# A change to a kernel

A Trainium2 kernel in raw Bass. Each change is traced through the code before it is run; then its result is given, and at the end why.

## The inputs

From the reference program:

~~~python
kernel_name = 'mk_gnn_preln_d4_gnn_r64_623f81'
~~~

The reference program's inputs, by name, type and shape:

~~~text
x: float32 [100000, 64]
src: int32 [25000]
dst: int32 [25000]
edge_attr_32: float32 [25000, 32]
edge_weight: float32 [25000]
edge_weight1: float32 [25000, 1]
L0_gnn_W3: float32 [128, 64]
L0_gnn_b3: float32 [128]
L0_gnn_W4: float32 [64, 128]
L0_gnn_b4: float32 [64]
L1_gnn_t: float32 [1]
L2_gnn_u: float32 [16, 1]
L2_gnn_W1: float32 [97, 128]
L2_gnn_b1: float32 [128]
L2_gnn_W2: float32 [128, 64]
L2_gnn_b2: float32 [64]
L3_gnn_W: float32 [64, 128]
L3_gnn_b: float32 [64]
~~~

## The kernel

This version passes the check below. Parts that the changes do not touch are left out, as marked.

~~~python
import concourse.bass as bass
from concourse import mybir
from contextlib import ExitStack
N, C, E = 100000, 64, 25000
HID = 128
ATTR = 32
P = 125
T = E // P
U = 4
CE = U * P
CHUNKS = T // U
PAIRS = CHUNKS // 2
ND = N // P
# ... lines 14 to 19 left out
TW = C + 1
LISTS = 6
LIST_U = {k: 4 if k < 4 else 2 if k < 6 else 1 for k in range(2, LISTS + 1)}
U2 = max(LIST_U.values())
NR = P * 209
# ... lines 25 to 30 stand in the diff
        term.append(term[-1] * k)
    term.reverse()
    c = [1]
# ... lines 34 to 41 left out
    def __init__(self, eng, sem, base=0):
        self.eng, self.sem, self.base, self.n = eng, sem, base, 0
# ... lines 44 to 51 left out
def gnn(nc, x, src_pad, dst_pad, attr, w, w3t, b3, w4t, b4, t_in, u_in, w1, b1, w2, b2, wl3, bl3, ratios, out):
# ... lines 53 to 69 left out
    with ctx:
# ... lines 71 to 73 left out
            def sem(name):
                used.append(nc.alloc_semaphore(name))
                return used[-1]
# ... lines 77 to 83 left out
        sb = lambda name, shape, dt=f32: ctx.enter_context(nc.sbuf_tensor(name, shape, dt))
        two = [ctx.enter_context(nc.psum_tensor(f"banks{i}", [128, 2, 512], f32)) for i in range(4)]
        bank = [two[i // 2][:, i % 2, :] for i in range(8)]
        pool_went_on, pe_went_on = (ctx.enter_context(nc.semaphore(n)) for n in ("pool_went_on", "pe_went_on"))
        ident = sb("ident", [128, 128])
# ... lines 89 to 98 left out
        khl = sb("khl", [P, T, 3])
        place = sb("place", [P, ND])
        pos_f = sb("pos_f", [P, T])
# ... lines 102 to 108 stand in the diff
        b3_sb, b1_sb, b1u, bl3_sb = sb("b3_sb", [HID, 1]), sb("b1_sb", [HID, 1]), sb("b1u", [HID, 1]), sb("bl3_sb", [C, 1])
        b4B, b2B, c0B = sb("b4B", [P, C]), sb("b2B", [P, C]), sb("c0B", [P, C])
        rat = sb("rat", [P, TERMS + 1])
        tB, uB, scale = sb("tB", [P, 1]), sb("uB", [HID, 1]), sb("scale", [P, 1])
        eps = sb("eps", [P, 1])
        one = sb("one", [P, 1])
# ... lines 115 to 119 left out
        def brd(a, n, f=C):
            return a.unsqueeze(2).to_broadcast([P, n, f])
        def rows(a, n):
            return a.unsqueeze(1).to_broadcast([P, n, a.shape[-1]])
        def exists(n, m, k):
            return not isinstance(m, int) or 0 <= 2 * m + k < n
# ... lines 126 to 134 left out
        def ln_centre(dve, link, X, s, xc, n):
            link(dve.tensor_reduce(out=s, in_=X, axis=AX.X, op=ALU.add))
            return dve.scalar_tensor_tensor(out=xc, in0=brd(s, n), scalar=-1.0 / C, in1=X, op0=ALU.mult, op1=ALU.add)
        def ln_square(act, xc, sq):
            return act.activation(sq, xc, ACT.Square)
        def ln_var(dve, sq, v):
            return dve.tensor_reduce(out=v, in_=sq, axis=AX.X, op=ALU.add)
        def ln_std(act, v, sd):
            return act.activation(sd, v, ACT.Sqrt, bias=eps[:, :], scale=1.0 / C)
        def ln_relu(dve, link, sd, rs, xc, h, n):
            link(dve.reciprocal(rs, sd))
            return dve.scalar_tensor_tensor(out=h, in0=xc, scalar=0.0, in1=brd(rs, n), op0=ALU.max, op1=ALU.mult)
        def fwd(pe, ps, X, f, last_sem):
            pe.sem_inc(pe_went_on, 1)
# ... lines 149 to 154 stand in the diff
                ins = pe.transpose(ps[0:P, u * f:(u + 1) * f], S[0:f, u * P:(u + 1) * P], ident[0:f, 0:f])
            ins.then_inc(last_sem, 1)
        r3 = lambda a, n=U: a[:, :].rearrange("p (u f) -> p u f", u=n)
        def prows(ps, f=C):
            return ps[0:P, 0:U * f].rearrange("p (u f) -> p u f", f=f)
        with ExitStack() as st:
# ... lines 161 to 163 left out
            same = sb("same", [T // 2, 2 * P], u8)
# ... lines 165 to 187 left out
            with nc.Block() as block:
                @block.sync
                def _(sp):
                    col = lambda a: a.rearrange("(n o) -> n o", o=1)
                    for dst_sb, a in (
# ... lines 193 to 199 stand in the diff
                            (b3_sb[:, :], col(b3)), (b1_sb[:, :], col(b1)), (bl3_sb[:, :], col(bl3)),
                            (b4B[:, :], b4.partition_broadcast(P)), (b2B[:, :], b2.partition_broadcast(P)),
                            (rat[:, :], ratios.partition_broadcast(P)), (tB[:, :], t_in.partition_broadcast(P)),
                            (uB[:, :], u_in[0, :].partition_broadcast(HID))):
# ... lines 204 to 215 left out
                    sp.wait_ge(same_moved, 32)
                    sp.wait_ge(filled, 16 * (4 + len(lists)))
# ... lines 218 to 224 stand in the diff
                    pool.memset(none[:, :], 0.0).then_inc(none_begun, 1)
                    pool.wait_ge(none_begun, 1)
# ... lines 227 to 229 left out
                    pool.memset(ident[:, :], 0.0).then_inc(built, 1)
# ... lines 231 to 237 left out
                    pool.affine_select(out=ident[:, :], in_=ident[:, :], compare_op=ALU.not_equal, fill=1.0, base=0,
# ... lines 239 to 250 left out
                def _(pe):
                    pe.wait_ge(head_ready, 1)
                    pe.matmul(bank[4][0:P, 0:C], h0[:, :], w2_sb[:, :], start=True, stop=True).then_inc(c0_mm, 1)
# ... lines 254 to 275 left out
                def _(dve):
# ... lines 277 to 285 left out
                    dve.wait_ge(loaded, NLOAD)
# ... lines 287 to 297 left out
                    dve.tensor_scalar(h0[:, :], b1u[:, 0:1].to_broadcast([HID, P]), 0.0, None, ALU.max).then_inc(head_ready, 1)
# ... lines 299 to 357 left out
            with ExitStack() as s2:
                sb, sem, sems = alloc(s2)
                GC = 2 * U
                GN = ND // GC
                UW = T // GN
                ixd, ixs = ([sb(f"{n}{b}", [P, UW], i32) for b in range(2)] for n in ("ixd", "ixs"))
                gvd, gvs = ([sb(f"{n}{b}", [P, UW * NW]) for b in range(2)] for n in ("gvd", "gvs"))
                sentinel = sb("sentinel", [1, 2])
                got, begun, pads, rlink = sems("got"), sem("begun"), sem("pads"), sem("index_link")
# ... lines 367 to 376 stand in the diff
                xb_r, q_r, x1_r, o_r, dl = sem("xb_r"), sem("q_r"), sem("x1_r"), sem("o_r"), [sem(f"dense_link{i}") for i in range(4)]
                rG = lambda a: r3(a, GC)
                node_cols = lambda a, g: a.rearrange("(p c) f -> p c f", p=P)[:, bass.ds(g * GC, GC), :]
                with nc.Block() as block:
                    @block.gpsimd
                    def _(pool):
                        pool.memset(sentinel[:, :], -1.0).then_inc(begun, 1)
                        def turn(m, k):
                            g = 2 * m + k
                            a = (k + 1) % 2
                            if exists(GN, m, k + 1):
                                pool.wait_ge(x_in[a], (m + (k + 1) // 2) * 16 + 16)
                                if exists(GN, m, k - 1):
                                    pool.wait_ge(x1_r, g)
                                pool.sem_inc(pool_went_on, 1)
                                pool.tensor_tensor(out=rG(XB[a]), in0=X[a], in1=rows(b4B[:, :], GC), op=ALU.add).then_inc(xb_r, 1)
                            if exists(GN, m, k - 1):
# ... lines 394 to 396 left out
                                pool.sem_inc(pool_went_on, 1)
                                pool.tensor_tensor(out=rG(XOC[a]), in0=rG(XO[a]), in1=rows(c0B[:, :], GC), op=ALU.add).then_inc(xoc_r, 1)
                                cols = bass.ds((g - 1) * UW, UW)
                                pool.wait_ge(got[a], (m + (k - 1) // 2) * (32 * UW) + 32 * UW)
                                pool.sem_inc(pool_went_on, 1)
# ... lines 402 to 405 left out
                            if exists(GN, m, k + 1):
                                cols = bass.ds((g + 1) * UW, UW)
                                pool.sem_inc(pool_went_on, 1)
                                pool.tensor_copy(ixs[a][:, :], src_i[:, cols])
                                Chain(pool, rlink, g + 1).link(pool.tensor_copy(ixd[a][:, :], dst_i[:, cols]))
                                pool.sem_inc(pool_went_on, 1)
# ... lines 412 to 416 left out
                        pipeline(pool, turn, GN, 1, 1)
                    @block.sync
                    def _(sp):
# ... lines 420 to 423 left out
                        sp.dma_start(X[0], node_cols(x, 0)).then_inc(x_in[0], 16)
                        def turn(m, k):
                            g = 2 * m + k
                            b, q, a = k % 2, m + k // 2, (k - 1) % 2
                            if exists(GN, m, k - 1):
# ... lines 429 to 435 stand in the diff
                                sp.dma_start(node_cols(h1, g - 2), rG(H2[b])).then_inc(h_stored[b], 16)
                                sp.dma_start(node_cols(out, g - 2), rG(O[b])).then_inc(o_stored[b], 16)
                            if exists(GN, m, k + 2):
                                if exists(GN, m, k):
                                    sp.wait_ge(hx_stored[b], q * 16 + 16)
                                    sp.wait_ge(hT_mm, g * 2 + 2)
                                    sp.wait_ge(xb_r, g + 1)
                                sp.dma_start(X[b], node_cols(x, g + 2)).then_inc(x_in[b], 16)
                        pipeline(sp, turn, GN, 2, 2, first=-1)
                        for stored in (q_stored, hx_stored, h_stored, o_stored):
                            for b in range(2):
                                sp.wait_ge(stored[b], 16 * (GN // 2))
                    @block.vector
                    def _(dve):
                        def turn(m, k):
                            g = 2 * m + k
                            b, a = k % 2, (k + 1) % 2
                            if exists(GN, m, k):
                                dve.wait_ge(squared[0], g + 1)
                                ln_var(dve, rG(SQ[0]), v_[0][:, :]).then_inc(var_r[0], 1)
                            if exists(GN, m, k - 2):
                                dve.wait_ge(squared[1], g - 1)
                                ln_var(dve, rG(SQ[1]), v_[1][:, :]).then_inc(var_r[1], 1)
                            if exists(GN, m, k):
                                ch = Chain(dve, dl[0], g * 2)
# ... lines 461 to 467 stand in the diff
                                dve.wait_ge(std_r[1], g - 1)
                                if exists(GN, m, k - 4):
                                    dve.wait_ge(h_stored[b], (m + (k - 4) // 2) * 16 + 16)
                                    dve.wait_ge(o_stored[b], (m + (k - 4) // 2) * 16 + 16)
                                ch.link(ln_relu(dve, ch.link, sd_[1][:, :], rs_[1][:, :], rG(XC[1]), rG(H2[b]), GC))
                                dve.wait_ge(xoc_r, g - 1)
                                dve.tensor_tensor(out=O[b][:, :], in0=H2[b][:, :], in1=XOC[b][:, :], op=ALU.add).then_inc(o_r, 1)
                            if exists(GN, m, k - 1):
                                dve.wait_ge(q_r, g)
                                dve.wait_ge(xb_r, g)
                                if exists(GN, m, k - 3):
                                    dve.wait_ge(xoc_r, g - 2)
                                dve.tensor_tensor(out=XO[a][:, :], in0=XB[a][:, :], in1=Q[a][:, :], op=ALU.add).then_inc(x1_r, 1)
# ... lines 481 to 494 left out
                        pipeline(dve, turn, GN, 1, 2)
                    @block.scalar
                    def _(act):
                        def turn(m, k):
                            if exists(GN, m, k):
                                act.wait_ge(var_r[0], 2 * m + k + 1)
                                ln_std(act, v_[0][:, :], sd_[0][:, :]).then_inc(std_r[0], 1)
                            if exists(GN, m, k - 2):
                                act.wait_ge(var_r[1], 2 * m + k - 1)
                                ln_std(act, v_[1][:, :], sd_[1][:, :]).then_inc(std_r[1], 1)
                            if exists(GN, m, k - 1):
                                b = (k - 1) % 2
                                act.wait_ge(q_mm, 2 * m + k)
                                if exists(GN, m, k - 3):
                                    act.wait_ge(q_stored[b], (m + (k - 3) // 2) * 16 + 16)
                                act.activation(Q[b][:, :], bank[4][0:P, 0:GC * C], ACT.Copy).then_inc(q_r, 1)
# ... lines 511 to 517 stand in the diff
                            if exists(GN, m, k):
                                for h in range(2):
                                    act.wait_ge(z_mm, (2 * m + k) * 2 + h + 1)
                                    act.activation(Z[h][:, :], bank[2 + h][0:HID, 0:CE], ACT.Relu, bias=b3_sb[:, :]).then_inc(z_r, 1)
                            if exists(GN, m, k - 1):
                                act.wait_ge(centred[1], 2 * m + k)
                                ln_square(act, XC[1][:, :], SQ[1][:, :]).then_inc(squared[1], 1)
                        pipeline(act, turn, GN, 1, 2)
                    @block.tensor
                    def _(pe):
                        def turn(m, k):
                            if not exists(GN, m, k):
# ... lines 530 to 546 stand in the diff
                                        in_offset=bass.IndirectOffsetOnAxis(ap=ix[:, u:u + 1], axis=0)).then_inc(sem_, 16)
        def scatter(pool, table, ix, rows_sb, f, sem_, limit=N):
            for u in range(U):
# ... lines 550 to 552 left out
        def list_count(dve, link, n, fits, pairs_f, count, tiles):
# ... lines 554 to 556 left out
            link(dve.tensor_reduce(out=pairs_f, in_=fits, axis=AX.X, op=ALU.add))
# ... lines 558 to 567 left out
        class Sort:
# ... lines 569 to 586 left out
            def one_hots(self, dve, m, k, i):
# ... lines 588 to 605 left out
                dve.sem_inc(self.src_free[i], 1)
# ... lines 607 to 617 left out
            def begin(self, pe):
                if self.first:
                    pe.sem_inc(self.place_added, 1)
# ... lines 621 to 636 left out
            def copy_places(self, act, c, i):
                act.wait_ge(self.place_added, c * 2 + i + 1)
                act.activation(place[:, :].rearrange("p (a c) -> p a c", a=2), self.run[0:P, :, 0:HALF], ACT.Copy)\
# ... lines 640 to 642 left out
        with ExitStack() as st:
            sb, sem, sems = alloc(st)
            XD, QSD = sb("x_dst", [P, T, C]), sb("qs_dst", [P, T, C])
# ... lines 646 to 652 stand in the diff
                    "ix_ready", "ixe_ready", "gathered", "mT", "scanned", "sums_back", "sum", "x_kept", "agg", "aT_mm", "aT", "z_mm", "z", "q_mm", "q", "q_kept", "sent"))
                m1 = sem("c1_zero")
                sort = Sort((sb, sem, sems), 0)
                col_bank, row_bank = bank[0], bank[1]
                with nc.Block() as block:
                    @block.gpsimd
                    def _(pool):
                        def gathers(m, k):
# ... lines 661 to 666 left out
                            pool.sem_inc(pool_went_on, 1)
                            gather(pool, GS[b], C, hx.rearrange("n (a f) -> (n a) f", a=2), ixs[b], got[b])
                            gather(pool, GD[b], 2 * C, hx, ixd[b], got[b])
                        def scatters(m, k):
                            b, q = k % 2, m + k // 2
                            pool.wait_ge(q_r[b], q + 1)
                            pool.wait_ge(ixe_r[b], q + 1)
                            pool.sem_inc(pool_went_on, 1)
# ... lines 675 to 682 left out
                    def _(dve):
# ... lines 684 to 687 left out
                        def turn(m, k):
# ... lines 689 to 701 left out
                            dve.tensor_tensor_scan(S[b][:, :], mask_d[0:C, bass.ds((2 * m + k) * CE, CE)], col_bank[0:C, 0:CE],
                                                   S[1 - b][:, CE - 1:CE], ALU.mult, ALU.add).then_inc(s_r[b], 1)
# ... lines 704 to 707 left out
                            dve.tensor_tensor(out=r3(A[b]), in0=own_rows[:, :, 0:C], in1=prows(row_bank), op=ALU.add).then_inc(sum_r[b], 1)
                            dve.wait_ge(sum_r[b], q + 1)
                            dve.tensor_tensor(out=r3(A[b]), in0=r3(A[b]), in1=dinv, op=ALU.mult).then_inc(a_r[b], 1)
# ... lines 711 to 716 left out
                            dve.tensor_tensor(out=r3(QO[b]), in0=prows(row_bank), in1=dinv, op=ALU.mult).then_inc(q_r[b], 1)
                        pipeline(dve, turn, CHUNKS, 1, 1)
                    @block.scalar
                    def _(act):
                        def indices(c, i):
                            act.activation(ixs[i][:, :], src_i[:, bass.ds(c * U, U)], ACT.Copy, scale=2.0)
                            act.activation(ixd[i][:, :], dst_i[:, bass.ds(c * U, U)], ACT.Copy).then_inc(ix_r[i], 1)
                        def pair(j):
                            for b in range(2):
                                c = j * 2 + b
                                sort.copy_places(act, c, 0)
                                act.wait_ge(got[b], j * (32 * U) + 32 * U)
# ... lines 729 to 735 stand in the diff
                                act.wait_ge(sent[b], j * (16 * U))
                                act.activation(ixe[b][:, :], dst_end[:, bass.ds(c * U, U)], ACT.Copy).then_inc(ixe_r[b], 1)
                                act.wait_ge(q_r[b], j + 1)
                                act.activation(QSD[:, bass.ds(c * U, U), :], r3(QO[b]), ACT.Copy).then_inc(q_kept[b], 1)
# ... lines 740 to 745 left out
                    def _(pe):
                        sort.begin(pe)
                        def turn(m, k):
                            b, q = k % 2, m + k // 2
                            if exists(CHUNKS, m, k):
                                sort.select(pe, 2 * m + k, 0)
                                pe.wait_ge(s_r[b], q + 1)
                                if exists(CHUNKS, m, k - 1):
# ... lines 754 to 765 stand in the diff
                                pe.wait_ge(got[a], qa * (32 * U) + 32 * U)
                                fwd(pe, col_bank, r3(GS[a]), C, mT[a])
# ... lines 768 to 770 left out
            with ExitStack() as s2:
                sb, sem, sems = alloc(s2)
                G, Y, XC, SQ, H, O = ([sb(f"c2_{n}{b}", [P, U * C]) for b in range(2)] for n in ("g", "y", "xc", "sq", "h", "o"))
                s_, v_, sd_, rs_ = ([sb(f"c2_{n}{b}", [P, U]) for b in range(2)] for n in ("sum", "var", "std", "rstd"))
                S = [sb(f"c2_s{b}", [C, CE]) for b in range(2)]
# ... lines 776 to 780 left out
                with nc.Block() as block:
                    @block.gpsimd
                    def _(pool):
                        def gathers(m, k):
# ... lines 785 to 788 left out
                            pool.sem_inc(pool_went_on, 1)
                            gather(pool, G[b], C, qs, ixs[b], got[b])
                        def scatters(m, k):
# ... lines 792 to 794 left out
                            pool.sem_inc(pool_went_on, 1)
# ... lines 796 to 804 left out
                    def _(dve):
# ... lines 806 to 810 left out
                        def turn(m, k):
# ... lines 812 to 823 left out
                            dve.tensor_tensor_scan(S[b][:, :], mask_d[0:C, bass.ds((2 * m + k) * CE, CE)], bank[0][0:C, 0:CE],
                                                   S[1 - b][:, CE - 1:CE], ALU.mult, ALU.add).then_inc(s_r[b], 1)
# ... lines 826 to 831 left out
                            ln_centre(dve, ch.link, r3(Y[b]), s_[b][:, :], r3(XC[b]), U).then_inc(centred[b], 1)
# ... lines 833 to 846 left out
                    def _(act):
                        def indices(c, i):
                            act.activation(ixs[i][:, :], src_i[:, bass.ds(c * U, U)], ACT.Copy).then_inc(ix_r[i], 1)
# ... lines 850 to 914 left out
        with ExitStack() as st:
# ... lines 916 to 928 left out
            with nc.Block() as block:
# ... lines 930 to 985 left out
                def _(pe):
# ... lines 987 to 991 left out
                    for i in range(2):
                        ins = pe.transpose(bank[3 + i][0:P, 0:T // 2], end_row[:, i * P:(i + 1) * P], ident[0:T // 2, 0:T // 2])
# ... lines 994 to 998 left out
                def _(pool):
                    with pool.Fori(0, PAIRS) as j:
                        for b in range(2):
                            pool.wait_ge(lr_r[b], j + 1)
                            pool.sem_inc(pool_went_on, 1)
# ... lines 1004 to 1009 stand in the diff
            wk = sb("wk", [P, T])
            with ExitStack() as s2:
                sb, sem, sems = alloc(s2)
                G, M = ([sb(f"t1_{n}{b}", [P, U * C]) for b in range(2)] for n in ("g", "m"))
                TR = [sb(f"t1_tr{b}", [P, U * TW]) for b in range(2)]
                S = [sb(f"t1_s{b}", [C, CE]) for b in range(2)]
# ... lines 1016 to 1019 left out
                with nc.Block() as block:
                    @block.gpsimd
                    def _(pool):
                        with pool.Fori(0, PAIRS) as j:
                            for b in range(2):
                                pool.wait_ge(ix_r[b], j + 1)
                                pool.wait_ge(m_r[b], j)
                                pool.sem_inc(pool_went_on, 1)
                                gather(pool, G[b], C, h1, ixs[b], got[b])
                    @block.vector
                    def _(dve):
# ... lines 1031 to 1037 left out
                        def turn(m, k):
# ... lines 1039 to 1045 left out
                            if exists(CHUNKS, m, k):
# ... lines 1047 to 1052 left out
                                dve.tensor_tensor_scan(S[b][:, :], mask_s[0:C, bass.ds((2 * m + k) * CE, CE)], bank[4 * b][0:C, 0:CE],
                                                       S[1 - b][:, CE - 1:CE], ALU.mult, ALU.add).then_inc(s_r[b], 1)
                        pipeline(dve, turn, CHUNKS, 1, 0)
                    @block.scalar
                    def _(act):
                        def indices(c, i):
                            act.activation(ixs[i][:, :], dstS_i[:, bass.ds(c * U, U)], ACT.Copy).then_inc(ix_r[i], 1)
                        def pair(j):
                            for b in range(2):
# ... lines 1062 to 1067 left out
                                act.activation(r3(TR[b])[:, :, 0:C], prows(bank[4 * b + 1]), ACT.Copy).then_inc(row_r[b], 1)
                                act.activation(DEL[:, bass.ds(c * U, U), :], prows(bank[4 * b + 1]), ACT.Copy).then_inc(d_r[b], 1)
# ... lines 1070 to 1098 left out
            for k in range(2, LISTS + 1):
                UL, CL = LIST_U[k], LIST_U[k] * P
                with ExitStack() as s2:
# ... lines 1102 to 1107 left out
                    G, M, TR = tl("g", [P, UL * TW]), tl("m", [P, UL * TW]), tl("tr", [P, UL * TW])
                    gix, tix, lix = tl("gix", [P, UL], i32), tl("tix", [P, UL], i32), tl("lix", [P, UL], i32)
                    cont, endf, wr, actv, wa, tf, lf, ps3 = (tl(n, [P, UL]) for n in ("cont", "endf", "wr", "actv", "wa", "tf", "lf", "ps3"))
                    MKT, S = tl("maskT", [TW, CL]), tl("s", [TW, CL])
# ... lines 1112 to 1115 left out
                    dl, z_r = sem(nm + "link"), sem(nm + "zero")
# ... lines 1117 to 1119 left out
                    with nc.Block() as block:
# ... lines 1121 to 1129 left out
                        def _(pool):
                            with pool.Fori(0, pairs_of(pool)) as j:
# ... lines 1132 to 1138 left out
                                for b in range(2):
# ... lines 1140 to 1148 left out
                                    for u in range(UL):
                                        at = bass.IndirectOffsetOnAxis(ap=tix[b][:, u:u + 1], axis=0)
# ... lines 1151 to 1236 left out
            with nc.If(left > P):
                for first, STEPS in ((2, TERMS // 2), (2 + TERMS // 2, TERMS // 2 - 1)):
                    with ExitStack() as s2:
                        sb, sem, sems = alloc(s2)
                        G, TR = ([sb(f"tk{first}_{n}{b}", [P, U * TW]) for b in range(2)] for n in ("g", "tr"))
                        M = [sb(f"tk{first}_m{b}", [P, U * C]) for b in range(2)]
                        S = [sb(f"tk{first}_s{b}", [C, CE]) for b in range(2)]
# ... lines 1244 to 1357 left out
            with nc.Else():
                with ExitStack() as s2:
# ... lines 1360 to 1363 left out
                    G, G0, X, ACC, DL = sb("tl_g", [P, TW]), sb("tl_g0", [P, C]), sb("tl_x", [P, C]), sb("tl_acc", [P, C]), sb("tl_dl", [P, C])
# ... lines 1365 to 1368 left out
                    with nc.Block() as block:
# ... lines 1370 to 1383 left out
                        def _(pe):
                            pe.wait_ge(rows_in, 32)
                            pe.transpose(bank[0][0:P, 0:P], R[:, 1:2].to_broadcast([P, P]), ident[0:P, 0:P])
                            pe.transpose(bank[1][0:P, 0:P], R[:, 0:1].to_broadcast([P, P]), ident[0:P, 0:P]).then_inc(keys_T, 1)
                            with pe.Fori(0, TERMS - LISTS - 1) as i:
                                pe.wait_ge(x_r, i + 1)
                                pe.matmul(bank[2][0:P, 0:C], MT[:, :], X[:, :], start=True, stop=True).then_inc(g_mm, 1)
# ... lines 1391 to 1393 left out
                        def _(dve):
# ... lines 1395 to 1409 left out
                            dve.tensor_scalar(X[:, :], G0[:, :], ratios_py[LISTS + 1], None, ALU.mult).then_inc(x_r, 1)
                            dve.wait_ge(x_r, 1)
                            link(dve.tensor_copy(ACC[:, :], X[:, :]))
                            before = ch.n
                            with dve.Fori(0, TERMS - LISTS - 1) as i:
                                ch = Chain(dve, dl, i * 1 + before)
                                dve.wait_ge(g_mm, i + 1)
                                dve.tensor_scalar(X[:, :], bank[2][0:P, 0:C], rat[:, bass.ds(i + LISTS + 2, 1)], None, ALU.mult).then_inc(x_r, 1)
                                dve.wait_ge(x_r, i + 2)
                                ch.link(dve.tensor_tensor(out=ACC[:, :], in0=ACC[:, :], in1=X[:, :], op=ALU.add))
# ... lines 1420 to 1425 stand in the diff
                ixs, ixe = ([sb(f"l2_{n}{b}", [P, U], i32) for b in range(2)] for n in ("ixs", "ixe"))
                AR = [sb(f"l2_attr{b}", [P, U * (1 + 2 * ATTR)]) for b in range(2)]
                IN = [sb(f"l2_in{b}", [3 * ATTR, CE]) for b in range(2)]
                AS, AM, MEAN = ([t[i * ATTR:(i + 1) * ATTR, :] for t in IN] for i in range(3))
                big_all = [sb(f"l2_big{b}", [2 * ATTR, CE]) for b in range(2)]
                BM = [t[ATTR:2 * ATTR, :] for t in big_all]
                Z = [sb(f"l2_z{b}", [HID, CE]) for b in range(2)]
                swap = sb("l2_swap", [P, C])
                ix_r, ixe_r, got, a_in, a_T, sum_r, sc_r, mean_r, z_mm, z_r, l2_mm, o_r, sent = (sems(f"l2_{n}") for n in (
                    "ix_ready", "ixe_ready", "gathered", "attr_in", "attr_T", "sums", "scanned", "mean", "z_mm", "z", "rows_mm", "rows", "sent"))
# ... lines 1436 to 1438 left out
                with nc.Block() as block:
                    @block.gpsimd
                    def _(pool):
                        def gathers(m, k):
# ... lines 1443 to 1446 left out
                            pool.sem_inc(pool_went_on, 1)
                            gather(pool, G[b], C, out, ixs[b], got[b])
                        def scatters(m, k):
# ... lines 1450 to 1452 left out
                            pool.sem_inc(pool_went_on, 1)
# ... lines 1454 to 1467 left out
                    def _(dve):
# ... lines 1469 to 1474 left out
                        def turn(m, k):
                            if exists(CHUNKS, m, k):
# ... lines 1477 to 1483 left out
                                if exists(CHUNKS, m, k - 2):
                                    dve.wait_ge(z_mm[b], q)
# ... lines 1486 to 1491 left out
                                dve.tensor_tensor(out=MEAN[b], in0=AS[b], in1=bank[4 * b + 3][0:ATTR, 0:CE], op=ALU.mult).then_inc(mean_r[b], 1)
# ... lines 1493 to 1510 left out
                    def _(act):
                        def indices(c, i):
                            act.activation(ixs[i][:, :], srcS_i[:, bass.ds(c * U, U)], ACT.Copy).then_inc(ix_r[i], 1)
                        def pair(j):
                            for b in range(2):
# ... lines 1516 to 1519 left out
                                act.wait_ge(z_mm[b], j + 1)
                                act.wait_ge(l2_mm[b], j)
                                act.activation(Z[b][:, :], bank[4 * b + 1][0:HID, 0:CE], ACT.Relu, bias=b1u[:, :]).then_inc(z_r[b], 1)
                                act.wait_ge(sent[b], j * (16 * U))
                                act.activation(ixe[b][:, :], srcS_end[:, bass.ds(c * U, U)], ACT.Copy).then_inc(ixe_r[b], 1)
# ... lines 1525 to 1530 left out
                    def _(pe):
                        def turn(m, k):
                            if exists(CHUNKS, m, k + 1):
# ... lines 1534 to 1537 left out
                                pe.sem_inc(pe_went_on, 1)
                                for u in range(U):
                                    at = slice(u * P, (u + 1) * P)
                                    pe.transpose(bank[4 * b][0:2 * ATTR, at], r3(AR[b])[:, u, 1:1 + 2 * ATTR], ident[0:P, 0:P])
                                    ins = pe.transpose(bank[4 * b + 3][0:ATTR, at], r3(AR[b])[:, u, 0:1].to_broadcast([P, ATTR]), ident[0:P, 0:P])
                                ins.then_inc(a_T[b], 1)
                            if exists(CHUNKS, m, k):
                                b, q = k % 2, m + k // 2
                                pe.wait_ge(mean_r[b], q + 1)
                                pe.matmul(bank[4 * b + 1][0:HID, 0:CE], w1_sb[:, :], IN[b][:, :], start=True, stop=True).then_inc(z_mm[b], 1)
                                pe.wait_ge(z_r[b], q + 1)
                                if exists(CHUNKS, m, k - 2):
                                    pe.wait_ge(o_r[b], q)
                                for u in range(U):
# ... lines 1552 to 1557 stand in the diff
            with ExitStack() as s2:
                sb, sem, sems = alloc(s2)
                G, XC, SQ, H = ([sb(f"l3_{n}{b}", [P, 2 * U * C]) for b in range(2)] for n in ("g", "xc", "sq", "h"))
                s_, v_, sd_, rs_ = ([sb(f"l3_{n}{b}", [P, 2 * U]) for b in range(2)] for n in ("sum", "var", "std", "rstd"))
                ixs, ixd = ([sb(f"l3_{n}{b}", [P, U], i32) for b in range(2)] for n in ("ixs", "ixd"))
                HT = [[sb(f"l3_hT{k}{b}", [C, CE]) for b in range(2)] for k in range(2)]
                MX, BM, XT, R = ([sb(f"l3_{n}{b}", [C, CE]) for b in range(2)] for n in ("max", "big", "uv", "r"))
                ix_r, got, centred, squared, var_r, std_r, h_r, hT_mm, hT_r, uv_mm, big_r, mx_r, sum_r, r_r, r_back, res_r, kept = (sems(f"l3_{n}") for n in (
                    "ix_ready", "gathered", "centred", "squared", "var", "std", "h", "hT_mm", "hT", "uv_mm", "big", "max", "sum", "relu", "back", "res", "kept"))
                dl, m1 = sem("l3_link"), sem("l3_zero")
                rU = lambda a: r3(a, 2 * U)
                with nc.Block() as block:
                    @block.gpsimd
                    def _(pool):
                        with pool.Fori(0, PAIRS) as j:
                            for b in range(2):
# ... lines 1574 to 1576 left out
                                pool.sem_inc(pool_went_on, 1)
# ... lines 1578 to 1580 left out
                    def _(dve):
# ... lines 1582 to 1586 left out
                        def turn(m, k):
# ... lines 1588 to 1606 left out
                            if ahead:
# ... lines 1608 to 1610 left out
                                if exists(CHUNKS, m, k - 1):
                                    dve.wait_ge(hT_mm[a], qa)
                                ln_relu(dve, ch.link, sd_[a][:, :], rs_[a][:, :], rU(XC[a]), rU(H[a]), 2 * U).then_inc(h_r[a], 1)
                                assert ch.n == K, ch.n
                            if now:
# ... lines 1616 to 1624 left out
                                dve.tensor_tensor(out=XT[b][:, :], in0=MX[b][:, :], in1=bank[4 * b + 3][0:C, 0:CE], op=ALU.add).then_inc(sum_r[b], 1)
                        pipeline(dve, turn, CHUNKS, 1, 1)
                    @block.scalar
                    def _(act):
                        def indices(c, i):
                            act.activation(ixs[i][:, :], src_i[:, bass.ds(c * U, U)], ACT.Copy)
                            act.activation(ixd[i][:, :], dst_i[:, bass.ds(c * U, U)], ACT.Copy).then_inc(ix_r[i], 1)
                        def turn(m, k):
# ... lines 1633 to 1635 left out
                            if ahead:
# ... lines 1637 to 1639 left out
                                act.activation(RES[:, bass.ds((2 * m + k + 1) * U, U), :], rU(G[a])[:, U:2 * U, :], ACT.Copy).then_inc(kept[a], 1)
# ... lines 1641 to 1685 left out
            with ExitStack() as s2:
                sb, sem, sems = alloc(s2)
                O = [sb(f"fin_o{b}", [P, U * C]) for b in range(2)]
# ... lines 1689 to 1715 left out
def kernel(x, src, dst, edge_attr_32, edge_weight, edge_weight1, L0_gnn_W3, L0_gnn_b3, L0_gnn_W4, L0_gnn_b4, L1_gnn_t,
# ... lines 1717 to 1722 left out
    given = dict(x=x, src_pad=pad(src), dst_pad=pad(dst), edge_attr_32=edge_attr_32, edge_weight=edge_weight,
                 w3t=np.asarray(L0_gnn_W3).T, b3=L0_gnn_b3, w4t=np.asarray(L0_gnn_W4).T, b4=L0_gnn_b4, t=L1_gnn_t,
# ... lines 1725 to 1736 left out
~~~

## The check

Each version is built for the chip and then run in the instruction-level simulator with its race detector on. The run must end, and the outputs must be finite and agree with the reference within bounds. A version can fail by a data race, a semaphore race, a deadlock, NaN or inf, wrong values, a read of memory that it has not written, or a refusal by the build. The simulator fills memory that was never written with NaN and refuses most reads of bytes that still belong to an earlier tile.

## Change 1, to the kernel above

~~~diff
--- before.py
+++ after.py
@@ -25,6 +25,7 @@
 NOWHERE = E + 2
 NW = 3
 BIG = 3.0e38
+STOP = 0
 def taylor_ratios():
     term = [1]
     for k in range(M_TERMS, 0, -1):
@@ -102,7 +103,7 @@
         iota_lo, iota_hi = sb("iota_lo", [P, ND], f16), sb("iota_hi", [P, P], f16)
         tri_lt = sb("tri_lt", [P, P])
         node0 = sb("node0", [P, 1])
-        w3_sb, w4_sb = sb("w3_sb", [C, HID]), sb("w4_sb", [HID, C])
+        w3_sb, w4_sb = sb("w3_sb", [2 * C, HID]), sb("w4_sb", [HID, C])
         w1_sb, w1u = sb("w1_sb", [3 * ATTR, HID]), sb("w1u", [HID, 1])
         w2_sb = sb("w2_sb", [HID, C])
         wl3_sb, wu_sb = sb("wl3_sb", [C, 2, C]), sb("wu_sb", [C, C])
@@ -149,6 +150,19 @@
             for u in range(U):
                 ins = pe.transpose(ps[0:f, u * P:(u + 1) * P], X[:, u, 0:f], ident[0:P, 0:P])
             ins.then_inc(last_sem, 1)
+        def fwd_pairs(pe, ps, X, last_sem):
+            pe.sem_inc(pe_went_on, 1)
+            for i in range(U // 2):
+                ins = pe.transpose(ps[0:2 * C, i * P:(i + 1) * P], X[:, 2 * i * C:(2 * i + 2) * C], ident[0:P, 0:P])
+            ins.then_inc(last_sem, 1)
+        def w3_products(pe, ps, HT, last_sem):
+            for odd in range(2):
+                ins = pe.matmul(ps[0:HID, odd * (CE // 2):(odd + 1) * (CE // 2)], w3_sb[odd * C:(odd + 1) * C, :],
+                                HT[odd * C:(odd + 1) * C, :], start=True, stop=True)
+            ins.then_inc(last_sem, 1)
+        def tile_at(u):
+            at = (u % 2) * (CE // 2) + u // 2 * P
+            return slice(at, at + P)
         def back(pe, ps, S, f, last_sem):
             pe.sem_inc(pe_went_on, 1)
             for u in range(U):
@@ -193,7 +207,7 @@
                             (src_i[:, :], tile_major(src_pad[1:E + 1])), (dst_i[:, :], tile_major(dst_pad[1:E + 1])),
                             (dnx_i[:, :], tile_major(dst_pad[2:E + 2])),
                             (dst_row[:, :], tile_rows(dst_pad[1:E + 1])), (dst_row0[:, :], tile_rows(dst_pad[0:E])), (head[:, :, 4:5], w.rearrange("(t p o) -> p t o", p=P, o=1)),
-                            (w3_sb[:, :], w3t), (w4_sb[:, :], w4t), (w2_sb[:, :], w2),
+                            (w3_sb[0:C, :], w3t), (w3_sb[C:2 * C, :], w3t), (w4_sb[:, :], w4t), (w2_sb[:, :], w2),
                             (w1_sb[:, :], w1[0:3 * ATTR, :]),
                             (w1u[:, :], w1[3 * ATTR:3 * ATTR + 1, :].rearrange("o h -> h o")),
                             (wl3_sb[:, :, :], wl3.rearrange("(s c) o -> c s o", s=2)),
@@ -218,7 +232,7 @@
                     sp.wait_ge(tabs_ready, 2)
                     sp.dma_start(node_words.rearrange("(p c) o -> p c o", p=P), words[:, :, :]).then_inc(stored, 16)
                     sp.wait_ge(stored, 16)
-                NLOAD = 16 * 20
+                NLOAD = 16 * 21
                 @block.gpsimd
                 def _(pool):
                     pool.memset(zeros[:, :], 0.0).then_inc(empty_ready, 1)
@@ -367,10 +381,12 @@
                 words_link, xoc_r = sem("words_link"), sem("xoc_r")
                 XB, Q, XO, XOC, H2, O = ([sb(f"dn_{n}{b}", [P, GC * C]) for b in range(2)] for n in ("xb", "q", "x1", "x1c", "h2", "o"))
                 HX = [sb(f"dn_hx{b}", [P, GC, 2 * C]) for b in range(2)]
-                H1, X = [t[:, :, 0:C] for t in HX], [t[:, :, C:2 * C] for t in HX]
+                X = [t[:, :, C:2 * C] for t in HX]
+                H1 = [sb(f"dn_h1{b}", [P, GC * C]) for b in range(2)]
+                hx_r = sem("hx_r")
                 XC, SQ = [sb(f"dn_xc{i}", [P, GC * C]) for i in range(2)], [sb(f"dn_sq{i}", [P, GC * C]) for i in range(2)]
                 s_, v_, sd_, rs_ = ([sb(f"dn_{n}{i}", [P, GC]) for i in range(2)] for n in ("sum", "var", "std", "rstd"))
-                HT, Z = [sb(f"dn_hT{h}", [C, CE]) for h in range(2)], [sb(f"dn_z{h}", [HID, CE]) for h in range(2)]
+                HT, Z = [sb(f"dn_hT{h}", [2 * C, CE // 2]) for h in range(2)], [sb(f"dn_z{h}", [HID, CE]) for h in range(2)]
                 x_in, q_stored, hx_stored, h_stored, o_stored = (sems(n) for n in ("x_in", "q_stored", "hx_stored", "h_stored", "o_stored"))
                 centred, squared, var_r, std_r, h_r = sems("centred"), sems("squared"), sems("var_r"), sems("std_r"), sem("h_r")
                 hT_mm, hT_r, z_mm, z_r, q_mm = sem("hT_mm"), sem("hT_r"), sem("z_mm"), sem("z_r"), sem("q_mm")
@@ -429,7 +445,7 @@
                                 sp.wait_ge(q_r, g)
                                 sp.dma_start(node_cols(qs, g - 1), rG(Q[a])).then_inc(q_stored[a], 16)
                             if exists(GN, m, k):
-                                sp.wait_ge(h_r, g + 1)
+                                sp.wait_ge(hx_r, g + 1)
                                 sp.dma_start(node_cols(hx, g), HX[b][:, :, :]).then_inc(hx_stored[b], 16)
                             if exists(GN, m, k - 2):
                                 sp.wait_ge(o_r, g - 1)
@@ -461,7 +477,10 @@
                                 dve.wait_ge(std_r[0], g + 1)
                                 ch.link(dve.reciprocal(rs_[0][:, :], sd_[0][:, :]))
                                 ch.link(dve.tensor_tensor(out=rs_[0][:, :], in0=rs_[0][:, :], in1=words[:, bass.ds(g * GC, GC), 1], op=ALU.mult))
-                                dve.scalar_tensor_tensor(out=H1[b], in0=rG(XC[0]), scalar=0.0, in1=brd(rs_[0][:, :], GC),
+                                if exists(GN, m, k - 2):
+                                    dve.wait_ge(hT_mm, (g - 1) * 2)
+                                    dve.wait_ge(hx_r, g - 1)
+                                dve.scalar_tensor_tensor(out=rG(H1[b]), in0=rG(XC[0]), scalar=0.0, in1=brd(rs_[0][:, :], GC),
                                                          op0=ALU.max, op1=ALU.mult).then_inc(h_r, 1)
                             if exists(GN, m, k - 2):
                                 ch = Chain(dve, dl[1], (g - 2) * 2)
@@ -511,7 +530,8 @@
                             if exists(GN, m, k):
                                 for h in range(2):
                                     act.wait_ge(hT_mm, (2 * m + k) * 2 + h + 1)
-                                    act.activation(HT[h][:, :], bank[h][0:C, 0:CE], ACT.Copy).then_inc(hT_r, 1)
+                                    act.activation(HT[h][:, :], bank[h][0:2 * C, 0:CE // 2], ACT.Copy).then_inc(hT_r, 1)
+                                act.activation(HX[k % 2][:, :, 0:C], rG(H1[k % 2]), ACT.Copy).then_inc(hx_r, 1)
                             if exists(GN, m, k + 1):
                                 act.wait_ge(centred[0], 2 * m + k + 2)
                                 ln_square(act, XC[0][:, :], SQ[0][:, :]).then_inc(squared[0], 1)
@@ -530,17 +550,19 @@
                                 return
                             pe.wait_ge(h_r, 2 * m + k + 1)
                             for h in range(2):
-                                fwd(pe, bank[h], H1[k % 2][:, h * U:(h + 1) * U, :], C, hT_mm)
+                                fwd_pairs(pe, bank[h], H1[k % 2][:, h * U * C:(h + 1) * U * C], hT_mm)
                             for h in range(2):
                                 pe.wait_ge(hT_r, (2 * m + k) * 2 + h + 1)
-                                pe.matmul(bank[2 + h][0:HID, 0:CE], w3_sb[:, :], HT[h][:, :], start=True, stop=True).then_inc(z_mm, 1)
+                                w3_products(pe, bank[2 + h], HT[h], z_mm)
                             for h in range(2):
                                 pe.wait_ge(z_r, (2 * m + k) * 2 + h + 1)
                                 for u in range(U):
-                                    ins = pe.matmul(bank[4][0:P, (h * U + u) * C:(h * U + u + 1) * C], Z[h][:, u * P:(u + 1) * P], w4_sb[:, :],
+                                    ins = pe.matmul(bank[4][0:P, (h * U + u) * C:(h * U + u + 1) * C], Z[h][:, tile_at(u)], w4_sb[:, :],
                                                     start=True, stop=True)
                             ins.then_inc(q_mm, 1)
                         pipeline(pe, turn, GN, 0, 0)
+        if STOP == 1:
+            return
         def gather(pool, rows_sb, f, table, ix, sem_):
             for u in range(U):
                 pool.indirect_dma_start(out=rows_sb[:, u * f:(u + 1) * f], out_offset=None, in_=table,
@@ -646,7 +668,7 @@
             with ExitStack() as s2:
                 sb, sem, sems = alloc(s2)
                 GS, GD = [sb(f"c1_gs{b}", [P, U * C]) for b in range(2)], [sb(f"c1_gd{b}", [P, U * 2 * C]) for b in range(2)]
-                S, AT, Z = [sb(f"c1_s{b}", [C, CE]) for b in range(2)], [sb(f"c1_aT{b}", [C, CE]) for b in range(2)], [sb(f"c1_z{b}", [HID, CE]) for b in range(2)]
+                S, AT, Z = [sb(f"c1_s{b}", [C, CE]) for b in range(2)], [sb(f"c1_aT{b}", [2 * C, CE // 2]) for b in range(2)], [sb(f"c1_z{b}", [HID, CE]) for b in range(2)]
                 A, QO = [sb(f"c1_a{b}", [P, U * C]) for b in range(2)], [sb(f"c1_q{b}", [P, U * C]) for b in range(2)]
                 ixs, ixd, ixe = ([sb(f"c1_{n}{b}", [P, U], i32) for b in range(2)] for n in ("ixs", "ixd", "ixe"))
                 ix_r, ixe_r, got, mT, s_r, s_back, sum_r, x_kept, a_r, aT_mm, aT_r, z_mm, z_r, q_mm, q_r, q_kept, sent = (sems(f"c1_{n}") for n in (
@@ -729,7 +751,7 @@
                                 if not isinstance(j, int):
                                     indices(c + 2, b)
                                 act.wait_ge(aT_mm[b], j + 1)
-                                act.activation(AT[b][:, :], col_bank[0:C, 0:CE], ACT.Copy).then_inc(aT_r[b], 1)
+                                act.activation(AT[b][:, :], col_bank[0:2 * C, 0:CE // 2], ACT.Copy).then_inc(aT_r[b], 1)
                                 act.wait_ge(z_mm[b], j + 1)
                                 act.activation(Z[b][:, :], row_bank[0:HID, 0:CE], ACT.Relu, bias=b3_sb[:, :]).then_inc(z_r[b], 1)
                                 sort.copy_places(act, c, 1)
@@ -754,12 +776,12 @@
                                     pe.wait_ge(q_r[1 - b], m + (k + 1) // 2)
                                 back(pe, row_bank, S[b], C, s_back[b])
                                 pe.wait_ge(a_r[b], q + 1)
-                                fwd(pe, col_bank, r3(A[b]), C, aT_mm[b])
+                                fwd_pairs(pe, col_bank, A[b], aT_mm[b])
                                 pe.wait_ge(aT_r[b], q + 1)
-                                pe.matmul(row_bank[0:HID, 0:CE], w3_sb[:, :], AT[b][:, :], start=True, stop=True).then_inc(z_mm[b], 1)
+                                w3_products(pe, row_bank, AT[b], z_mm[b])
                                 pe.wait_ge(z_r[b], q + 1)
                                 for u in range(U):
-                                    ins = pe.matmul(row_bank[0:P, u * C:(u + 1) * C], Z[b][:, u * P:(u + 1) * P], w4_sb[:, :], start=True, stop=True)
+                                    ins = pe.matmul(row_bank[0:P, u * C:(u + 1) * C], Z[b][:, tile_at(u)], w4_sb[:, :], start=True, stop=True)
                                 ins.then_inc(q_mm[b], 1)
                             if exists(CHUNKS, m, k + 1):
                                 a, qa = (k + 1) % 2, m + (k + 1) // 2
@@ -1004,6 +1026,8 @@
                             scatter(pool, lists[2], ixl_t[b], lrec[b], 4, lr_sent[b], E + 1)
                     for b in range(2):
                         pool.wait_ge(lr_sent[b], 16 * U * PAIRS)
+        if STOP == 3:
+            return
         with ExitStack() as st:
             sb, sem, sems = alloc(st)
             DEL = sb("series", [P, T, C])
@@ -1420,6 +1444,8 @@
                             dve.sem_inc(x_r, 1)
                             dve.wait_ge(sums_mm, 1)
                             dve.tensor_copy(DL[:, :], bank[3][0:P, 0:C]).then_inc(dl_r, 1)
+            if STOP == 4:
+                return
             with ExitStack() as s2:
                 sb, sem, sems = alloc(s2)
                 G, H, O, D = ([sb(f"l2_{n}{b}", [P, U * C]) for b in range(2)] for n in ("g", "h", "o", "series"))
@@ -1552,6 +1578,8 @@
                                     ins = pe.matmul(bank[4 * b + 2][0:P, u * C:(u + 1) * C], Z[b][:, u * P:(u + 1) * P], w2_sb[:, :], start=True, stop=True)
                                 ins.then_inc(l2_mm[b], 1)
                         pipeline(pe, turn, CHUNKS, 1, 0)
+        if STOP == 5:
+            return
         with ExitStack() as st:
             sb, sem, sems = alloc(st)
             RES = sb("res", [P, T, C])
~~~

### Trace

1. The diff, hunk by hunk.
- `STOP = 0`, with four `if STOP == n: return` guards.
- `w3_sb` goes from [64, 128] to [128, 128].
- New helpers `fwd_pairs`, `w3_products` and `tile_at`.
- `w3t` is loaded twice, into `w3_sb[0:C]` and `w3_sb[C:2*C]`; `NLOAD` goes from 16*20 to 16*21.
- Dense block: `H1` gets its own buffers [125, 512]; new semaphore `hx_r`; `HT` becomes [128, 250].
- SP: the `hx` store waits on `hx_r`, no longer on `h_r`.
- DVE: new waits on `hT_mm` and `hx_r` before the write of `H1[b]`.
- ACT: copies `bank[h][0:128, 0:250]` to `HT[h]`, then `H1` to `HX[..][:, :, 0:C]`.
- PE: `fwd_pairs` into banks 0 and 1, `w3_products` into banks 2 and 3, `tile_at(u)` into `Z`.
- Block c1: `AT` becomes [128, 250]; `fwd_pairs` into `col_bank`, `w3_products` into `row_bank`, `tile_at(u)`.

2. Guards and load count. `STOP` is 0, so no `return` fires. One DMA is added and `NLOAD` rises by 16, from 320 to 336, which matches. The loop body that issues the DMAs is left out.

3. Space. `w3_sb` keeps 512 B per partition. `H1` adds 2 × 512 × 4 = 4096 B; each `HT` and `AT` shrinks from 2000 B to 1000 B. The total cannot be formed from the printed lines.

4. Does the layout give the same product? `fwd_pairs` with i = 0 transposes `X[:, 0:128]` (tiles 0 and 1) into `ps[0:128, 0:125]`. With i = 1 it transposes `X[:, 128:256]` (tiles 2 and 3) into `ps[0:128, 125:250]`. Even tiles land on partitions 0-63, odd tiles on 64-127. In `w3_products`, odd = 0 takes `w3_sb[0:64]` and `HT[0:64]` into columns 0:250 (tiles 0, 2). With odd = 1 it takes `w3_sb[64:128]` and `HT[64:128]` into columns 250:500 (tiles 1, 3). `tile_at` gives 0, 250, 125, 375 for u = 0..3, which are the columns of tiles 0..3. The arithmetic is unchanged, and every element of `HT` that is read was written by the [128, 250] copy.

5. Written-bits. Both matmuls have `start=True, stop=True` and write disjoint columns. The second clears the bank's bits but not the data, and nothing accumulates afterwards, so columns 0:250 survive.

6. Is `H1[b]` overwritten too early? GN = 800 / 8 = 100. DVE at g ≥ 2 runs `dve.wait_ge(hT_mm, (g - 1) * 2)` and `dve.wait_ge(hx_r, g - 1)`. PE raises `hT_mm` twice per turn, so turn g−2 ends at 2(g−1). ACT raises `hx_r` to g−1 in turn g−2. At g = 2 the waits are 2 and 1, at g = 50 they are 98 and 49, at g = 99 they are 196 and 98. Both readers of the earlier contents are complete.

7. Does ACT read `H1` after DVE wrote it? ACT has passed `act.wait_ge(hT_mm, 2g + 2)` before the new copy. That count comes from transposes behind `pe.wait_ge(h_r, g + 1)`, so the DVE write is complete through the chain.

8. Is `HX[b][:, :, 0:C]` written while the store of g−2 still reads it? ACT has no wait on `hx_stored`. SP issues the load of `X[b]` for g only after `sp.wait_ge(hx_stored[b], q * 16 + 16)` in turn g−2. `H1` of g is computed from the centred `X` of g; the DVE wait on `x_in` is in lines 481 to 494, left out. Given that wait, the chain runs store, load, centre, `h_r`, `hT_mm`, ACT copy. The store of g waits `hx_r ≥ g + 1`, which is the copy itself.

9. Does a new wait close a cycle? ACT's copy in turn g needs `hT_mm` 2g+2, so `h_r` g+1, so DVE in turn g. DVE there needs `std_r[0]` g+1, raised at the start of ACT's turn g, and `hx_r` g−1 from ACT's turn g−2. All point backwards. SP in turn g waits for `hx_r` g+1, while ACT in turn g waits only for `q_stored` of g−3, issued by SP in turn g−2. No cycle forms.

10. Bank reuse in the dense block. Before turn g+1, PE has passed `hT_r` 2g+2 and `z_r` 2g+2, so ACT's reads of banks 0 to 3 are complete. ACT rewrites `HT[h]` in turn g+1 after it waited on `z_mm` 2g+2 in turn g. `z_mm` sits on the second matmul, and the Trainium skill, "TensorE: Matmul & The Clock Gate", states that matmuls start and end in program order, so the increment covers both.

11. Block c1. `fwd_pairs` follows `pe.wait_ge(s_r[b], q + 1)`, so the scan has left `col_bank`. `w3_products` follows `a_r[b]`, which comes after the DVE read of `row_bank`. The next `fwd` into `col_bank` follows `aT_r[b]`. The wider partition range 0:128 is covered by the same waits.

12. Do the two matmuls of `w3_products` conflict with each other? The first has K = 64 with operands starting at partition 0; the second has operands starting at partition 64. The TensorE page ties the row tile to the operands' start partition, so these are row tiles (0, 0) and (64, 0), and it says matmuls in distinct row groups run concurrently, a few nanoseconds apart. Both write `ps[0:HID, ...]`: the same bank (2 + h, or `row_bank`), all four quadrants, columns 0:250 and 250:500. The Trainium skill, "PSUM — Partial Sum Buffer", states that different row tiles may not access one bank at the same time, that software has to synchronise them, and that two such writes into one bank × quadrant raised the collision error when measured. A different address in the same bank × quadrant still collides. The loop `for odd in range(2)` has no wait between the two, and the first matmul carries no increment; only `ins.then_inc(last_sem, 1)` follows. Program order of start and end, used in step 10, does not prevent overlap. Nothing separates the two writes.

13. Weighing. Layout, counts and waits close in steps 2 to 11, apart from the unprinted `x_in` wait in step 8. The unseparated pair in step 12 is present on every schedule. It is first met in the dense block at g = 0, h = 0, in bank 2, after `hT_r` reaches 1, and it recurs in block c1. The start partition 64 is a legal tile position, so the build should accept the operands. The forecast is a PSUM bank conflict between the two row-tile matmuls, reported as a data race; a pass remains possible if the checker treats two TensorE writes as ordered by their queue.

Verdict before the run: it fails with a data race (chance of passing: 30 in 100).

### Result

The version failed with a data race.

~~~text
PsumBankConflict: PSUM bank conflict (core 0): PE WRITE(banks1) and the earlier PE WRITE(banks1) both use PSUM bank 2, partitions 0-31, and nothing orders them: the earlier instruction is PE instruction #807 and engine PE is only synchronized with PE instructions through #804. PSUM collision: two Tensor Engine matmuls from different row tiles (stationary operands at SBUF partitions 0 and 64, tiling mode 64x128) write the same PSUM bank quadrant (partitions 0-127 and 0-127) without ordering. The PE array runs different row tiles of one tiling mode concurrently; on trn2 this is NRT error 1004 (PSUM_COLLISION) at 4 or more fp32 columns per matmul and silently wrong sums at 1-2 columns.
Prior Instruction I-1239 :  PE Matmult wait:S[hT_r]>=R[PE_tmp_1236] out=[dt.float32@banks1_set:[[1024, 128], [1, 250]]] in=[dt.float32@dn_hT0_set:[[250, 64], [1, 250]], dt.float32@w3_sb_set:[[128, 64], [1, 128]]] start_tensor_calc=True stop_tensor_calc=True tile_size=(64, 128) tile_position=(0, 0) 
Current Instruction I-1240 :  PE Matmult out=[dt.float32@banks1_set+250:[[1024, 128], [1, 250]]] in=[dt.float32@dn_hT0_set+16000:[[250, 64], [1, 250]], dt.float32@w3_sb_set+8192:[[128, 64], [1, 128]]] start_tensor_calc=True stop_tensor_calc=True tile_size=(64, 128) tile_position=(64, 0)  update:S[z_mm]++1
~~~

## Trying a fix

Step 12 found it: I-1239 and I-1240 are the two `w3_products` matmuls, tile positions (0, 0) and (64, 0), both writing bank 2. The second needs a wait on the first's completion. Block c1 calls the same helper, so it gets the wait too.

~~~diff
--- before.py
+++ after.py
@@ -156,6 +156,9 @@
                 ins = pe.transpose(ps[0:2 * C, i * P:(i + 1) * P], X[:, 2 * i * C:(2 * i + 2) * C], ident[0:P, 0:P])
             ins.then_inc(last_sem, 1)
-        def w3_products(pe, ps, HT, last_sem):
+        def w3_products(pe, ps, HT, last_sem, half_sem, count):
             for odd in range(2):
+                if odd:
+                    ins.then_inc(half_sem, 1)
+                    pe.wait_ge(half_sem, count)
                 ins = pe.matmul(ps[0:HID, odd * (CE // 2):(odd + 1) * (CE // 2)], w3_sb[odd * C:(odd + 1) * C, :],
                                 HT[odd * C:(odd + 1) * C, :], start=True, stop=True)
@@ -384,5 +387,5 @@
                 X = [t[:, :, C:2 * C] for t in HX]
                 H1 = [sb(f"dn_h1{b}", [P, GC * C]) for b in range(2)]
-                hx_r = sem("hx_r")
+                hx_r, w3_half = sem("hx_r"), sem("w3_half")
                 XC, SQ = [sb(f"dn_xc{i}", [P, GC * C]) for i in range(2)], [sb(f"dn_sq{i}", [P, GC * C]) for i in range(2)]
                 s_, v_, sd_, rs_ = ([sb(f"dn_{n}{i}", [P, GC]) for i in range(2)] for n in ("sum", "var", "std", "rstd"))
@@ -554,5 +557,5 @@
                             for h in range(2):
                                 pe.wait_ge(hT_r, (2 * m + k) * 2 + h + 1)
-                                w3_products(pe, bank[2 + h], HT[h], z_mm)
+                                w3_products(pe, bank[2 + h], HT[h], z_mm, w3_half, (2 * m + k) * 2 + h + 1)
                             for h in range(2):
                                 pe.wait_ge(z_r, (2 * m + k) * 2 + h + 1)
@@ -675,4 +678,5 @@
                     "ix_ready", "ixe_ready", "gathered", "mT", "scanned", "sums_back", "sum", "x_kept", "agg", "aT_mm", "aT", "z_mm", "z", "q_mm", "q", "q_kept", "sent"))
                 m1 = sem("c1_zero")
+                w3_half = sems("c1_w3_half")
                 sort = Sort((sb, sem, sems), 0)
                 col_bank, row_bank = bank[0], bank[1]
@@ -779,5 +783,5 @@
                                 fwd_pairs(pe, col_bank, A[b], aT_mm[b])
                                 pe.wait_ge(aT_r[b], q + 1)
-                                w3_products(pe, row_bank, AT[b], z_mm[b])
+                                w3_products(pe, row_bank, AT[b], z_mm[b], w3_half[b], q + 1)
                                 pe.wait_ge(z_r[b], q + 1)
                                 for u in range(U):
~~~

Each first product now raises its own semaphore and the second starts only at that count. In the dense block the counts run 1 to 200, in c1 from 1 to 25 for each buffer. Each next increment follows its wait in PE order, so no semaphore race or deadlock arises. The remaining risks are three more semaphores, registers for the counts, and a later fault that the first one hid, such as the unprinted `x_in` chain for `HX`. A pass is likely. Chance of passing: 86 in 100.

The patched version passed the check.

The run confirms that the waits order the two products and that no later fault showed behind the first; the patched version was not run on a chip. The patch cures the fault: the second matmul starts only after the first has raised `w3_half`. It gives up the overlap of the two row tiles within each pair, and keeps the paired transposes and the half-height products. No run tested the c1 hunk alone.

## Why change 1 failed

The rule stands in the message and in the Trainium skill, "PSUM — Partial Sum Buffer", which agree: different row tiles of one tiling mode must not write one bank × quadrant unordered, even at disjoint columns. The kernel before the change issued the `w3_sb` product as one matmul per bank, from partition 0, so that product had no second row tile. A chip would meet the fault too: the page measured error 1004 at 4 or more fp32 columns per matmul, and these write 250.

The trace in hindsight. Step 12 decided it, and it holds. The message confirms bank 2 and h = 0 (`dn_hT0`) of step 13; it does not print g. The result settles both doubts of step 13: the build accepted start partition 64, and the checker does not take queue order as ordering across row tiles. Step 8 rested on an unprinted `x_in` wait, steps 2 and 3 on left-out lines. The patched version passed with those parts unchanged apart from three more semaphores, so they likely hold. The recurrence in c1 was not reached in the failing run; the patched version has a wait there as well.

To carry over. When a change splits a matmul into halves whose operands start at different partitions (0 and 64), check that the halves share no PSUM bank × quadrant or that a wait or an explicit drain separates them; disjoint columns and TensorE program order are not enough.
